# A change to a kernel

A Trainium2 kernel in raw Bass. Each change is traced through the code before it is run; then its result is given, and at the end why.

## The reference

~~~python
import numpy as np
import jax
import jax.numpy as jnp
def _softmax(x, axis=-1):
    return jax.nn.softmax(x, axis=axis)
def _gelu(x):
    return jax.nn.gelu(x, approximate=True)
def _silu(x):
    return jax.nn.silu(x)
def _sigmoid(x):
    return jax.nn.sigmoid(x)
def _layernorm(x, axis=-1, eps=1e-05):
    m = jnp.mean(x, axis=axis, keepdims=True)
    v = jnp.var(x, axis=axis, keepdims=True)
    return (x - m) / jnp.sqrt(v + eps)
def _scatter_add(tgt, idx, src, axis=0):
    return tgt.at[idx].add(src)
def _segment_sum(src, seg, n):
    return jax.ops.segment_sum(src, seg, n)
kernel_name = 'mk_adj_ffn_d1_adj_r2_af7ca8'
def setup_inputs(seed: int=0):
    np.random.seed(seed)
    _w = jnp.asarray
    def _rec_inputs():
        import jax
        import jax.numpy as jnp
        _gk = jax.random.key(seed)
        x = 7.22e-05 + 1 * jax.random.normal(jax.random.fold_in(_gk, 1), (16, 512, 128), jnp.float32)
        _w = (1.0 + jnp.arange(512, dtype=jnp.float32)) ** (-0.5)
        _w = _w / _w.mean()
        _pij = jnp.clip(0.00390625 * _w[:, None] * _w[None, :], 0.0, 1.0)
        _a = jax.random.uniform(jax.random.fold_in(_gk, 2), (16, 512, 512)) < _pij
        adj = _a.astype(jnp.int32)
        return (x, adj)
    x, adj = _rec_inputs()
    def _L0_gnn_setup():
        import jax, jax.numpy as jnp
        import numpy as np
        B, N, IN_F, OUT_F = (32, 512, 128, 128)
        ALPHA = 0.2
        NEG_INF = -9000000000000000.0
        key = jax.random.key(seed)
        k1, k2, k3, k4 = jax.random.split(key, 4)
        h = jax.random.normal(k1, (B, N, IN_F), dtype=jnp.float32)
        adj = jax.random.randint(k2, (B, N, N), 0, 2, dtype=jnp.int32)
        W = jax.random.normal(k3, (OUT_F, IN_F), dtype=jnp.float32) * 0.05
        a = jax.random.normal(k4, (1, 2 * OUT_F), dtype=jnp.float32) * 0.05
        return {'h': h, 'adj': adj, 'W': W, 'a': a}
    _L0_gnn_all = _L0_gnn_setup()
    _L0_gnn_in = {k: v for k, v in _L0_gnn_all.items() if k in ('W', 'a')}
    del _L0_gnn_all
    def _L0_ffn_setup():
        import math
        import jax, jax.numpy as jnp
        import numpy as np
        CAPACITY_FACTOR = 1.25
        TOP_K = 2
        LN_EPS = 1e-05
        def _layer_norm(x, gamma, beta):
            mu = jnp.mean(x, axis=-1, keepdims=True)
            var = jnp.var(x, axis=-1, keepdims=True)
            return (x - mu) * jax.lax.rsqrt(var + LN_EPS) * gamma + beta
        key = jax.random.key(seed)
        ks = jax.random.split(key, 4)
        B, S, D, F, E = (8, 2048, 128, 256, 8)
        x = jax.random.normal(ks[0], (B, S, D), dtype=jnp.float32)
        Wr = jax.random.normal(ks[1], (D, E), dtype=jnp.float32) / np.sqrt(D)
        br = jnp.zeros((E,), jnp.float32)
        W1 = jax.random.normal(ks[2], (E, D, F), dtype=jnp.float32) / np.sqrt(D)
        b1 = jnp.zeros((E, F), jnp.float32)
        W2 = jax.random.normal(ks[3], (E, F, D), dtype=jnp.float32) / np.sqrt(F)
        b2 = jnp.zeros((E, D), jnp.float32)
        gamma = jnp.ones((D,), jnp.float32)
        beta = jnp.zeros((D,), jnp.float32)
        return {'x': x, 'Wr': Wr, 'br': br, 'W1': W1, 'b1': b1, 'W2': W2, 'b2': b2, 'gamma': gamma, 'beta': beta}
    _L0_ffn_all = _L0_ffn_setup()
    _L0_ffn_in = {k: v for k, v in _L0_ffn_all.items() if k in ('Wr', 'br', 'W1', 'b1', 'W2', 'b2', 'gamma', 'beta')}
    del _L0_ffn_all
    return {'x': x, 'adj': adj, 'L0_gnn_W': _L0_gnn_in['W'], 'L0_gnn_a': _L0_gnn_in['a'], 'L0_ffn_Wr': _L0_ffn_in['Wr'], 'L0_ffn_br': _L0_ffn_in['br'], 'L0_ffn_W1': _L0_ffn_in['W1'], 'L0_ffn_b1': _L0_ffn_in['b1'], 'L0_ffn_W2': _L0_ffn_in['W2'], 'L0_ffn_b2': _L0_ffn_in['b2'], 'L0_ffn_gamma': _L0_ffn_in['gamma'], 'L0_ffn_beta': _L0_ffn_in['beta']}
def reference(x, adj, L0_gnn_W, L0_gnn_a, L0_ffn_Wr, L0_ffn_br, L0_ffn_W1, L0_ffn_b1, L0_ffn_W2, L0_ffn_b2, L0_ffn_gamma, L0_ffn_beta):
    import jax
    import jax.numpy as jnp
    def _L0_gnn_ref(h, adj, W, a):
        import jax, jax.numpy as jnp
        import numpy as np
        B, N, IN_F, OUT_F = (32, 512, 128, 128)
        ALPHA = 0.2
        NEG_INF = -9000000000000000.0
        Wh = jnp.einsum('bni,oi->bno', h, W)
        a1 = a[0, :OUT_F]
        a2 = a[0, OUT_F:]
        si = Wh @ a1
        sj = Wh @ a2
        e = jax.nn.leaky_relu(si[:, :, None] + sj[:, None, :], negative_slope=ALPHA)
        attention = jnp.where(adj > 0, e, NEG_INF)
        attention = jax.nn.softmax(attention, axis=-1)
        h_prime = jnp.einsum('bij,bjo->bio', attention, Wh)
        return jax.nn.elu(h_prime)
    def _L0_ffn_ref(x, Wr, br, W1, b1, W2, b2, gamma, beta):
        import math
        import jax, jax.numpy as jnp
        import numpy as np
        CAPACITY_FACTOR = 1.25
        TOP_K = 2
        LN_EPS = 1e-05
        def _layer_norm(x, gamma, beta):
            mu = jnp.mean(x, axis=-1, keepdims=True)
            var = jnp.var(x, axis=-1, keepdims=True)
            return (x - mu) * jax.lax.rsqrt(var + LN_EPS) * gamma + beta
        B, S, D = x.shape
        E = Wr.shape[1]
        N = B * S
        K = TOP_K
        logits = jnp.mean(x, axis=1) @ Wr + br
        routing_weights = jax.nn.softmax(logits, axis=-1)
        capacity = float(math.ceil(N * CAPACITY_FACTOR / E))
        expected_loads = routing_weights.sum(axis=0) * (N / B)
        scale = jnp.where(expected_loads > capacity, capacity / expected_loads, 1.0)
        routing_weights = jax.nn.softmax(routing_weights * scale, axis=-1)
        rw_tok = jnp.broadcast_to(routing_weights[:, None, :], (B, S, E)).reshape(N, E)
        top_w, top_i = jax.lax.top_k(rw_tok, K)
        top_w = jax.nn.softmax(top_w, axis=-1)
        xf = x.reshape(N, D)
        h = jax.nn.gelu(jnp.einsum('nd,edf->enf', xf, W1) + b1[:, None, :], approximate=False)
        y = jnp.einsum('enf,efd->end', h, W2) + b2[:, None, :]
        w_dense = jnp.zeros((N, E), x.dtype).at[jnp.arange(N)[:, None], top_i].add(top_w)
        out = jnp.einsum('ne,end->nd', w_dense, y).reshape(B, S, D)
        out = _layer_norm(out + x, gamma, beta)
        return out
    x = x + _L0_gnn_ref(_layernorm(x, axis=-1), adj, L0_gnn_W, L0_gnn_a)
    x = x + _L0_ffn_ref(_layernorm(x, axis=-1), L0_ffn_Wr, L0_ffn_br, L0_ffn_W1, L0_ffn_b1, L0_ffn_W2, L0_ffn_b2, L0_ffn_gamma, L0_ffn_beta)
    return x
_drawn_inputs = setup_inputs
def setup_inputs(seed=0):
    import zlib
    import numpy as np
    out = dict(_drawn_inputs(seed))
    spreads = {'L0_ffn_br': (0.0, 0.1),
     'L0_ffn_b1': (0.0, 0.381),
     'L0_ffn_b2': (0.0, 0.28),
     'L0_ffn_gamma': (1.0, 0.2),
     'L0_ffn_beta': (0.0, 0.1)}
    factors = {}
    for name, (base, spread) in spreads.items():
        noise = np.random.default_rng([zlib.crc32(name.encode()), seed]).standard_normal(out[name].shape)
        drawn = base * np.exp(spread * noise) if base else spread * noise
        out[name] = jnp.asarray(drawn.astype(out[name].dtype))
    for name, factor in factors.items():
        out[name] = (out[name] * factor).astype(out[name].dtype)
    return out
~~~

## The kernel

This version passes the check below. Parts that the changes do not touch are left out, as marked.

~~~python
from contextlib import ExitStack
import concourse.bass as bass
from concourse import mybir
F32 = mybir.dt.float32
F32R = mybir.dt.float32r
BF16 = mybir.dt.bfloat16
I32 = mybir.dt.int32
U32 = mybir.dt.uint32
ALU = mybir.AluOpType
ACT = mybir.ActivationFunctionType
AX_X = mybir.AxisListType.X
P = 128
# ... lines 13 to 16 left out
TOP_K = 2
def gat_moe_kernel(nc, x, adj, gnn_w, gnn_a, w_router, b_router, w1, b1, w2, b2, gamma, beta, out):
    B, N, D = x.shape
    E, _, F = w1.shape
    T = N // P
    FC = F // P
    KC = TOP_K * FC
    WHX = D + 3
    BANK = 512
    assert D == P and N == BANK and T * T == 16 and B % 2 == 0 and B >= 8 and KC == 4
    capacity = float(-(-int(B * N * CAPACITY_FACTOR) // E))
# ... lines 28 to 30 left out
    with ExitStack() as ctx:
        def sb(name, shape, dt=F32):
            return ctx.enter_context(nc.sbuf_tensor(name, shape, dt))
        def psum(name, shape, dt=F32):
            return ctx.enter_context(nc.psum_tensor(name, shape, dt))
        def sem(name):
            return ctx.enter_context(nc.semaphore(name))
# ... lines 38 to 43 left out
        idle_in = sb("idle_in", [P, N], BF16)
# ... lines 45 to 82 left out
        wr_sb = sb("wr_sb", [P, E])
        br_sb = sb("br_sb", [B, E])
        b1_sb = sb("b1_sb", [E, F])
        b2_sb = sb("b2_sb", [E, D])
        expert_iota = sb("expert_iota", [B, E])
        r_logit = sb("r_logit", [B, E])
        r_scaled = sb("r_scaled", [B, E])
        r_exp = sb("r_exp", [B, E])
        r_weight = sb("r_weight", [B, E])
        r_scale = sb("r_scale", [B, E])
# ... lines 93 to 98 left out
        onehot = sb("onehot", [B, TOP_K, E])
        w_diag = sb("w_diag", [B, B, TOP_K])
        onehot_t = sb("onehot_t", [E, B, TOP_K])
        w_dense_t = sb("w_dense_t", [E, B])
        top_exp = sb("top_exp", [B, 2])
        r_neg = sb("r_neg", [B, 1])
        gate_bc = sb("gate_bc", [P, B * TOP_K])
        b1_sel = sb("b1_sel", [P, FC, B * TOP_K])
        b2_rows = sb("b2_rows", [B, D])
        b2_spread = nc.dram_tensor("b2_spread", [B, D], F32, kind="Internal")
        w1_parts = sb("w1_parts", [P, E, 2, F], F32R)
        w2r = [sb(f"w2r{i}", [P, TOP_K, FC, D]) for i in range(2)]
        w2s = [sb(f"w2s{i}", [P, TOP_K, FC, D]) for i in range(2)]
# ... lines 112 to 117 left out
            h_exp = early("h_exp", [P, T * D])
            x1_part = early("x1_part", [P, T * D])
# ... lines 120 to 126 stand in the diff
                 for buf in (logit, prob_t) for q in range(T)]
        zs, zn, out_sb, zg = spare[0:2], spare[2:4], spare[4:6], spare[6]
# ... lines 129 to 132 left out
        lt_ps = [banks[:, 4, :], banks[:, 5, :]]
# ... lines 134 to 177 left out
        s_x2t_ps = sem("x2_transposed")
        s_x2t = sem("x2t_ready")
        s_rps = sem("router_psum")
        s_rdve = sem("router_vector")
        s_ract = sem("router_scalar")
# ... lines 183 to 189 stand in the diff
        s_x2e = sem("x2_last_tiles")
        s_x2f = sem("x2_before_last_ready")
# ... lines 192 to 198 stand in the diff
        s_hid_ps = sem("hidden_in_psum")
        s_hid = sem("hidden_ready")
# ... lines 201 to 216 left out
        s_store = [sem("out_stored0"), sem("out_stored1")]
        router_steps = {}
# ... lines 219 to 226 stand in the diff
            def load_x(b):
                if b >= 4:
                    sp.wait_ge(s_x[b % 4], 16 * (b // 4))
                sp.dma_start(x_all[:, b, :].rearrange("p (t d) -> p t d", t=T), x_dram[b]).then_inc(s_x[b % 4], 16)
            def load_small():
                sp.dma_start(beta_less_one[:], beta.rearrange("(a d) -> a d", a=1).to_broadcast([P, D])).then_inc(s_gb, 16)
                sp.dma_start(gamma_bc[:], gamma.rearrange("(a d) -> a d", a=1).to_broadcast([P, D])).then_inc(s_gb, 16)
                sp.dma_start(wr_sb[:], w_router).then_inc(s_rw, 16)
                sp.dma_start(br_sb[:], b_router.rearrange("(a e) -> a e", a=1).to_broadcast([B, E])).then_inc(s_rw, 16)
                sp.dma_start(b1_sb[:], b1).then_inc(s_rw, 16)
                sp.dma_start(b2_sb[:], b2).then_inc(s_rw, 16)
            sp.dma_start(gnn_w_sb[:], gnn_w).then_inc(s_gw, 16)
            sp.dma_start(a_src[:], gnn_a[0:1, 0:D].rearrange("a d -> d a")).then_inc(s_gw, 16)
            sp.dma_start(a_dst[:], gnn_a[0:1, D:2 * D].rearrange("a d -> d a")).then_inc(s_gw, 16)
            load_x(0)
            load_x(1)
            sp.wait_ge(s_adj[0], 16)
            load_x(2)
            load_x(3)
            for b in range(4, B):
                sp.wait_ge(s_mask, b - 3)
                load_x(b)
                if b == 5:
                    sp.dma_start(w1_parts[:, :, 1, :].bitcast(F32), w1.rearrange("e p f -> p e f")).then_inc(s_w1raw, 16)
# ... lines 251 to 262 stand in the diff
                    sp.wait_ge(s_w2, TOP_K * (b - 1))
                for k in range(TOP_K):
# ... lines 265 to 280 stand in the diff
                    sp.wait_ge(s_o, b + 1)
                    sp.dma_start(out_dram[b], out_sb[par].rearrange("p (t d) -> p t d", t=T)).then_inc(s_store[par], 16)
            sp.wait_ge(s_o, B - 1)
            sp.dma_start(out_dram[END], out_sb[0].rearrange("p (t d) -> p t d", t=T)).then_inc(s_store[0], 16)
            for t in range(T):
                sp.wait_ge(s_o_last, t + 1)
                sp.dma_start(out_dram[B - 1, :, t, :], out_sb[1][:, t * D:(t + 1) * D]).then_inc(s_out_last, 16)
            sp.wait_ge(s_out_last, 16 * T)
            sp.wait_ge(s_store[0], 16 * (B // 2))
            sp.wait_ge(s_store[1], 16 * (B // 2 - 1))
        @block.gpsimd
        def _(pool):
# ... lines 293 to 297 left out
            nc.gpsimd.iota(expert_iota[:], pattern=[[1, E]], base=0, channel_multiplier=0,
# ... lines 299 to 304 left out
            def norms(b):
                first, second = b < B, 0 <= b - NORM_LAG <= END
                kinds = slice(0 if first else 1, 2 if second else 1)
# ... lines 308 to 333 left out
            def scale_x2(b):
# ... lines 335 to 337 left out
                pool.wait_ge(s_n2, 2 * b + 2)
                for t in range(T):
# ... lines 340 to 350 stand in the diff
                nc.gpsimd.tensor_scalar(veps2[:, pair], mv2[:, pair, 1], LN_EPS, 1.0, ALU.add, ALU.mult).then_inc(s_n2e, 1)
                pool.wait_ge(s_n2e, 1 + 2 * i)
                nc.gpsimd.tensor_tensor(rstd2[:, pair], veps2[:, pair], minus_half[:, pair], ALU.pow).then_inc(s_n2e, 1)
            def step(n):
                if 0 <= n + 3 <= END + NORM_LAG:
                    norms(n + 3)
                if 0 <= n - 2 <= END:
# ... lines 358 to 364 left out
            load_adj(2)
            norms(2)
# ... lines 367 to 374 stand in the diff
            pool.wait_ge(s_gb, 32)
            nc.gpsimd.tensor_scalar(beta_less_one[:], beta_less_one[:], -1.0, 1.0, ALU.add, ALU.mult).then_inc(s_const, 1)
            pool.wait_ge(s_const, 4)
            pool.wait_ge(s_idx, 1)
            e = pool.value_load(top_idx[0:1, 1:2], min_val=0, max_val=E - 1)
            pool.wait_ge(s_w1lo, 4)
            nc.gpsimd.tensor_copy(w1_pair[0][:, 1], w1_parts[:, e]).then_inc(s_pick[1], 1)
# ... lines 382 to 390 stand in the diff
                if b >= 1:
                    pool.wait_ge(s_pch3, base)
# ... lines 393 to 399 left out
                pool.wait_ge(s_pch3, base + 3)
                nc.gpsimd.tensor_tensor(nb3[par][:], nm3[:], rstd3[par][:], ALU.mult).then_inc(s_pch3, 1)
# ... lines 402 to 407 stand in the diff
            pool.wait_ge(s_pch3, 4 * (B - 1))
            pool.wait_ge(s_zn, T * (b - 1))
# ... lines 410 to 417 left out
        def _(dve):
            nc.vector.memset(idle_in[:], 1.0).then_inc(s_dconst, 1)
# ... lines 420 to 427 left out
            nc.vector.tensor_scalar(gnn_w_centred[:], gnn_w_sb[:], w_mean[:, 0:1], None, ALU.subtract).then_inc(s_centre, 1)
            def stats1(b):
                dve.wait_ge(s_x[b % 4], 16 * (b // 4) + 16)
                if b >= 2:
                    dve.wait_ge(s_norm, 2 * (b - 1))
                for t in range(0, T, 2):
                    nc.vector.bn_stats(bn12[b % 2][:, 0, t:t + 2, :].rearrange("p t k -> p (t k)"),
                                       x_all[:, b, t * D:(t + 2) * D].rearrange("p (t d) -> p d t", t=2)).then_inc(s_bn1, 1)
            def make_mask(b):
                dve.wait_ge(s_adj[b % 2], 16 * (b // 2) + 16)
                nc.vector.tensor_scalar(mask[:], adj_sb[b % 2][:], 0.0, -MASKED, ALU.is_le, ALU.mult).then_inc(s_mask, 1)
            def masked_max(b, t):
                if t == 0:
                    dve.wait_ge(s_mask, b + 1)
                    dve.wait_ge(s_dst, b + 1)
                nc.vector.tensor_tensor_reduce(out=masked_dst[b % 2][:, t, :], in0=mask[:, t, :], in1=dst_ps, scale=1.0,
                                               scalar=-3e38, op0=ALU.add, op1=ALU.max,
                                               accum_out=dst_max[:, t:t + 1]).then_inc(s_md, 1)
            def shift_max(b):
                dve.wait_ge(s_md, T * b + T)
                nc.vector.tensor_tensor(z_max[:], whx[b % 3][:, :, 1], dst_max[:], ALU.add).then_inc(s_shift, 1)
            def shift_row(b):
                dve.wait_ge(s_shift, 4 * b + 1)
                nc.vector.scalar_tensor_tensor(out=row_max[:], in0=z_max[:], scalar=ALPHA, in1=z_max[:], op0=ALU.mult,
                                               op1=ALU.max).then_inc(s_shift, 1)
            def shift_low(b):
                dve.wait_ge(s_shift, 4 * b + 2)
                if b >= 1:
                    dve.wait_ge(s_leaky, T * b)
                nc.vector.scalar_tensor_tensor(out=shift_neg[:], in0=whx[b % 3][:, :, 1], scalar=ALPHA, in1=row_max[:],
                                               op0=ALU.mult, op1=ALU.subtract).then_inc(s_shift, 1)
            def shift_high(b):
                dve.wait_ge(s_shift, 4 * b + 2)
                nc.vector.tensor_tensor(shift_pos[b % 2][:], whx[b % 3][:, :, 1], row_max[:], ALU.subtract).then_inc(s_shift, 1)
            def logits(b, t):
                if t == 0:
                    dve.wait_ge(s_shift, 4 * b + 4)
                dve.wait_ge(s_leaky, T * b + t + 1)
                if b >= 1:
                    dve.wait_ge(s_lt, T * (b - 1) + t + 1)
                nc.vector.scalar_tensor_tensor(out=logit[:, t, :], in0=masked_dst[b % 2][:, t, :],
                                               scalar=shift_pos[b % 2][:, t:t + 1], in1=leaky[:, t, :],
                                               op0=ALU.add, op1=ALU.max).then_inc(s_logit, 1)
            def invert_sums(b):
                if b >= 1:
                    dve.wait_ge(s_hatt, T * b)
                dve.wait_ge(s_av, T * b + T)
                nc.vector.reciprocal(inv_sum[:], av_ps[:, :, D]).then_inc(s_inv, 1)
            def residual_pos(b):
                dve.wait_ge(s_hatt, T * b + T)
                nc.vector.scalar_tensor_tensor(out=x1_part[:], in0=h_att[:].rearrange("p t d -> p (t d)"), scalar=0.0,
                                               in1=x_all[:, b, :], op0=ALU.max, op1=ALU.add).then_inc(s_x1p, 1)
            def residual_neg(b):
                dve.wait_ge(s_hexp, b + 1)
                dve.wait_ge(s_x1p, b + 1)
                nc.vector.scalar_tensor_tensor(out=x1_all[:, b, :], in0=h_exp[:], scalar=1.0, in1=x1_part[:],
                                               op0=ALU.min, op1=ALU.add).then_inc(s_x1, 1)
            def stats2(b):
                dve.wait_ge(s_x1, b + 1)
                if b >= 2:
                    dve.wait_ge(s_n2, 2 * (b - 1))
                for t in range(0, T, 2):
                    nc.vector.bn_stats(bn12[(b + NORM_LAG) % 2][:, 1, t:t + 2, :].rearrange("p t k -> p (t k)"),
                                       x1_all[:, b, t * D:(t + 2) * D].rearrange("p (t d) -> p d t", t=2)).then_inc(s_bn2, 1)
            def scale_x2_last(t):
                tile = slice(t * D, (t + 1) * D)
# ... lines 494 to 499 stand in the diff
                if 0 <= n + 4 <= B - 1:
                    stats1(n + 4)
                if 0 <= n <= B - 1:
                    shift_low(n)
                if 0 <= n - 2 <= END:
                    stats2(n - 2)
                if 0 <= n <= B - 1:
                    shift_high(n)
                if 0 <= n + 1 <= B - 1:
                    masked_max(n + 1, 0)
                if 0 <= n <= B - 1:
                    logits(n, 0)
                if 0 <= n <= B - 1:
                    logits(n, 1)
                if 0 <= n - 1 <= END:
                    invert_sums(n - 1)
                if 0 <= n + 1 <= B - 1:
                    masked_max(n + 1, 1)
                if 0 <= n <= B - 1:
                    logits(n, 2)
                if 0 <= n + 1 <= B - 1:
                    masked_max(n + 1, 2)
                if 0 <= n <= B - 1:
                    logits(n, 3)
                if 0 <= n + 1 <= B - 1:
                    masked_max(n + 1, 3)
                if 0 <= n - 1 <= END:
                    residual_pos(n - 1)
                if 0 <= n + 1 <= B - 1:
                    shift_max(n + 1)
                if 0 <= n + 2 <= B - 1:
                    make_mask(n + 2)
                if 0 <= n + 1 <= B - 1:
                    shift_row(n + 1)
            stats1(0)
            stats1(1)
            make_mask(0)
            for t in range(T):
                masked_max(0, t)
            shift_max(0)
# ... lines 540 to 551 stand in the diff
            masked_max(1, 2)
# ... lines 553 to 562 stand in the diff
                    dve.wait_ge(s_hid_ps, KC * (b - 1))
                dve.wait_ge(s_hi, b + 1)
                nc.vector.tensor_tensor(x2t_lo[par][:], x2t_all[:, b, :], x2t_hi[par][:].bitcast(F32),
                                        ALU.subtract).then_inc(s_x2lo, 1)
# ... lines 567 to 572 left out
            def residual_pos_tile(t):
                b, tile = B - 1, slice(t * D, (t + 1) * D)
# ... lines 575 to 577 left out
            def residual_neg_tile(t):
                b, tile = B - 1, slice(t * D, (t + 1) * D)
# ... lines 580 to 583 left out
            def stats_tile(t):
                b, tile = B - 1, slice(t * D, (t + 1) * D)
# ... lines 586 to 591 left out
            residual_neg(END)
            stats2(END)
# ... lines 594 to 608 left out
            aggregate_tile(2)
            residual_neg_tile(3)
            stats_tile(3)
# ... lines 612 to 617 stand in the diff
                ins.then_inc(s_rdve, 1)
                dve.wait_ge(s_rdve, rc[0])
# ... lines 620 to 630 left out
            link(nc.vector.scalar_tensor_tensor(out=r_logit[:], in0=r_ps[0:B, 0:E], scalar=1.0 / N, in1=br_sb[:],
# ... lines 632 to 635 left out
            split_x2t_lo(0)
            dve.wait_ge(s_ract, 1)
# ... lines 638 to 643 stand in the diff
            link(nc.vector.tensor_tensor(r_scaled[:], r_weight[:], r_scale[:], ALU.mult))
            link(nc.vector.max(top_val[:], r_scaled[:]))
# ... lines 646 to 650 left out
            for k in range(TOP_K):
# ... lines 652 to 656 left out
            link(nc.vector.tensor_scalar(top_w[:, 0:1], top_exp[:, 1:2], 1.0, r_s2[:, 3:4], ALU.subtract, ALU.mult))
            router_steps["difference"] = rc[0]
            dve.wait_ge(s_rps, 4)
            link(nc.vector.tensor_copy(onehot_t[:], r_ps[0:E, 0:TOP_K * B].rearrange("e (k b) -> e b k", k=TOP_K)))
# ... lines 661 to 665 left out
            for k in range(TOP_K):
# ... lines 667 to 669 left out
            link(nc.vector.tensor_copy(b1_sel[:], r2_ps[:, 64:64 + FC * B * TOP_K].rearrange("p (c n) -> p c n", c=FC)))
            router_steps["selected"] = rc[0]
            dve.wait_ge(s_rps, 6)
            link(nc.vector.tensor_copy(gate_bc[:], r_ps[:, 64:64 + B * TOP_K]))
            router_steps["spread"] = rc[0]
            link(nc.vector.tensor_tensor(onehot_t[:], onehot_t[:],
                                         gate_bc[0:E].rearrange("e (b k) -> e b k", k=TOP_K), ALU.mult))
            link(nc.vector.tensor_tensor(w_dense_t[:], onehot_t[:, :, 0], onehot_t[:, :, 1], ALU.add))
            router_steps["dense"] = rc[0]
            dve.wait_ge(s_rps, 7)
# ... lines 680 to 687 stand in the diff
            def add_beta(b):
                par = b % 2
# ... lines 690 to 713 left out
            def scale_gamma(b):
                par = b % 2
                dve.wait_ge(s_zn, T * b + T)
                if b >= 1:
                    dve.wait_ge(s_o, b)
                nc.vector.tensor_tensor(zg.rearrange("p (t d) -> p t d", t=T), zn[par].rearrange("p (t d) -> p t d", t=T),
                                        gamma_bc[:].unsqueeze(1).to_broadcast([P, T, D]), ALU.mult).then_inc(s_zg, 1)
            def finish(b):
                par = b % 2
                if b >= 2:
                    dve.wait_ge(s_store[par], 16 * (b // 2))
                dve.wait_ge(s_zg, b + 1)
                dve.wait_ge(s_x1b, b + 1)
                nc.vector.tensor_tensor(out_sb[par], zg, x1_all[:, b, :], ALU.add).then_inc(s_o, 1)
            dve.wait_ge(s_gb, 32)
            dve.wait_ge(s_x2, T * END)
# ... lines 730 to 734 left out
            dve.wait_ge(s_b2mix[0], 16)
            dve.wait_ge(s_x2t_ps, B)
            add_b2(0)
            add_b2(1)
            def step2(n):
# ... lines 740 to 751 left out
                if 0 <= n - 1 <= END - 1:
                    scale_gamma(n - 1)
                if 0 <= n - 1 <= END - 1:
                    finish(n - 1)
            for n in range(B - 2):
                step2(n)
            def gamma_tile(t):
                par, tile = 1, slice(t * D, (t + 1) * D)
                nc.vector.scalar_tensor_tensor(out=zn[par][:, tile], in0=last_y_ps[t], scalar=mv3[par][:, t, 0:1],
                                               in1=gamma_bc[:], op0=ALU.subtract, op1=ALU.mult).then_inc(s_zg_last, 1)
            def out_tile(t):
                b, par, tile = B - 1, 1, slice(t * D, (t + 1) * D)
# ... lines 764 to 771 left out
            def last_stats(t):
                b, par = B - 1, (B - 1) % 2
                if t == 0:
                    dve.wait_ge(s_mv3, T * (B - 1))
                    dve.wait_ge(s_pch3, 4 * (b - 1))
                dve.wait_ge(s_y_last, t + 1)
# ... lines 778 to 791 stand in the diff
            gamma_tile(1)
            finish(END)
            last_stats(2)
# ... lines 795 to 797 left out
            last_stats(3)
# ... lines 799 to 804 left out
        def _(act):
            def copy_xnt(b):
                act.wait_ge(s_xt_ps, b + 1)
                if b >= 1:
                    act.wait_ge(s_wh_ps, b)
                nc.scalar.copy(xnt[:], tr_ps).then_inc(s_xt, 1)
            def copy_wh(b):
                act.wait_ge(s_wh_ps, b + 1)
                if b < 3:
                    act.wait_ge(s_dconst, 5)
                else:
                    act.wait_ge(s_av, T * (b - 2))
                    act.wait_ge(s_shift, 4 * (b - 2))
                act.wait_ge(s_norm, 2 * b + 2)
                for t in range(T):
                    nc.scalar.activation(whx[b % 3][:, t, 0:D + 2], wh_ps[:, t, 0:D + 2], ACT.Copy,
                                         scale=rstd12[b % 4][:, 0, t:t + 1]).then_inc(s_wh, 1)
            def leaky_part(b, t):
                if t == 0:
                    act.wait_ge(s_shift, 4 * b + 3)
                if b >= 1:
                    act.wait_ge(s_logit, T * (b - 1) + t + 1)
                nc.scalar.activation(leaky[:, t, :], masked_dst[b % 2][:, t, :], ACT.Identity,
                                     bias=shift_neg[:, t:t + 1], scale=ALPHA).then_inc(s_leaky, 1)
# ... lines 829 to 852 left out
            def probs(b, t):
                act.wait_ge(s_lt, T * b + t + 1)
                if b >= 1:
                    act.wait_ge(s_av, T * (b - 1) + t + 1)
                nc.scalar.activation(prob_t[:, t, :], lt_ps[t % 2], ACT.Exp).then_inc(s_prob, 1)
            def copy_x2t(b):
                act.wait_ge(s_x2t_ps, b + 1)
                nc.scalar.activation(x2t_all[:, b, :], tr_ps, ACT.Copy, accum_out=x2_sum[:, b:b + 1]).then_inc(s_x2t, 1)
            def scale_x2_before_last():
                b, c = END, END + NORM_LAG
                act.wait_ge(s_x1, b + 1)
                act.wait_ge(s_n2, 2 * b + 2)
                for t in range(T):
                    tile = slice(t * D, (t + 1) * D)
                    nc.scalar.activation(x_all[:, b, tile], x1_all[:, b, tile], ACT.Identity, bias=nb2[c % 2][:, t:t + 1],
                                         scale=rstd12[c % 4][:, 1, t:t + 1]).then_inc(s_x2f, 1)
            def split_w1_hi(part):
                es = slice(part * E // 4, (part + 1) * E // 4)
                act.wait_ge(s_w1raw, 16)
                nc.scalar.copy(w1_parts[:, es, 0, :], w1_parts[:, es, 1, :].bitcast(F32)).then_inc(s_w1hi, 1)
            def step(n):
                if 0 <= n - 1 <= END:
                    normalize(n - 1)
                if 0 <= n <= B - 1:
                    probs(n, 1)
                if 0 <= n - 1 <= END:
                    exp_h(n - 1)
                if 0 <= n + 2 <= B - 1:
                    copy_wh(n + 2)
                if 0 <= n <= B - 1:
                    probs(n, 2)
                if 0 <= n <= B - 1:
                    probs(n, 3)
                if 0 <= n + 1 <= B - 1:
                    leaky_part(n + 1, 0)
                if 0 <= n + 1 <= B - 1:
                    leaky_part(n + 1, 1)
                if 0 <= n - 2 <= END:
                    copy_x2t(n - 2)
                if 0 <= n + 1 <= B - 1:
                    leaky_part(n + 1, 2)
                if 0 <= n + 1 <= B - 1:
                    leaky_part(n + 1, 3)
                if 0 <= n + 3 <= B - 1:
                    copy_xnt(n + 3)
                if 0 <= n + 1 <= B - 1:
                    probs(n + 1, 0)
            def split_hi(b):
                par = b % 2
                if b >= 2:
                    act.wait_ge(s_hid_ps, KC * (b - 1))
                nc.scalar.copy(x2t_hi[par][:], x2t_all[:, b, :]).then_inc(s_hi, 1)
            copy_xnt(0)
            act.wait_ge(s_prep_ps, 1)
            nc.scalar.copy(wh_weights[:], dst_ps[:, 0:D + 2]).then_inc(s_prep, 1)
            copy_wh(0)
            copy_xnt(1)
            copy_wh(1)
            for t in range(T):
# ... lines 912 to 918 stand in the diff
            normalize(B - 2)
            probs(B - 1, 1)
            exp_h(B - 2)
            probs(B - 1, 2)
# ... lines 923 to 931 stand in the diff
            split_hi(0)
            split_hi(1)
# ... lines 934 to 936 left out
            act.wait_ge(s_x2t_ps, B)
            nc.scalar.copy(x2t_all[:, B - 1, :], tr_ps).then_inc(s_x2t, 1)
            act.wait_ge(s_idx, 1)
            e = act.value_load(top_idx[0:1, 0:1], min_val=0, max_val=E - 1)
            act.wait_ge(s_w1lo, 4)
            nc.scalar.copy(w1_pair[0][:, 0], w1_parts[:, e]).then_inc(s_pick[0], 1)
# ... lines 943 to 945 left out
            nc.scalar.activation(top_exp[:], top_val[:, 0:TOP_K], ACT.Exp, bias=r_neg[:]).then_inc(s_ract, 1)
# ... lines 947 to 950 left out
            def norm_z(b):
# ... lines 952 to 955 left out
                for t in range(T):
                    tile = slice(t * D, (t + 1) * D)
                    nc.scalar.activation(zn[par][:, tile], zs[par][:, tile], ACT.Identity, bias=nb3[par][:, t:t + 1],
                                         scale=rstd3[par][:, t:t + 1]).then_inc(s_zn, 1)
            def apply_gelu(b):
                par = b % 2
                if b >= 2:
                    act.wait_ge(s_y, b - 1)
                for kc in range(KC):
                    k, c = kc // FC, kc % FC
                    act.wait_ge(s_hid_ps, KC * b + kc + 1)
                    nc.scalar.activation(hidden[par][:, kc, :], hid_ps[kc], ACT.Gelu,
                                         bias=b1_sel[:, c, b * TOP_K + k:b * TOP_K + k + 1]).then_inc(s_hid, 1)
            def scale_w2(b):
# ... lines 970 to 973 left out
                for k in range(TOP_K):
                    nc.scalar.activation(w2s[par][:, k], w2r[par][:, k], ACT.Copy,
                                         scale=gate_bc[:, b * TOP_K + k:b * TOP_K + k + 1]).then_inc(s_w2, 1)
            act.wait_ge(s_rdve, router_steps["selected"])
            apply_gelu(0)
# ... lines 979 to 981 left out
            def step2(n):
                if 0 <= n + 1 <= B - 1:
                    apply_gelu(n + 1)
# ... lines 985 to 987 left out
                    scale_w2(n + 1)
                if 0 <= n - 1 <= END - 1:
# ... lines 990 to 1004 stand in the diff
                if b >= 1:
                    pe.wait_ge(s_xt, b)
# ... lines 1007 to 1010 left out
            def project(b):
                pe.wait_ge(s_xt, b + 1)
                if b >= 1:
                    pe.wait_ge(s_wh, T * b)
                for t in range(T):
                    last = nc.tensor.matmul(wh_ps[:, t, 0:D + 2], xnt[:, t * P:(t + 1) * P], wh_weights[:],
                                            start=True, stop=True)
                last.then_inc(s_wh_ps, 1)
# ... lines 1019 to 1026 left out
            def transpose_x2(b):
                if b == B - 1:
                    pe.wait_ge(s_x2e, T)
                elif b == END:
# ... lines 1031 to 1038 left out
                last.then_inc(s_x2t_ps, 1)
            def transpose_logits(b, t):
# ... lines 1041 to 1043 left out
                for c in range(T):
                    last = nc.tensor.transpose(lt_ps[t % 2][:, c * P:(c + 1) * P], logit[:, t, c * P:(c + 1) * P],
# ... lines 1046 to 1060 left out
            def step(n):
                if 0 <= n - 3 <= END:
# ... lines 1063 to 1071 left out
                if 0 <= n + 2 <= B - 1:
                    project(n + 2)
# ... lines 1074 to 1086 left out
            keep_busy(8)
# ... lines 1088 to 1096 left out
            project(0)
            keep_busy(5)
            spread_dst(0)
            transpose_x(1)
            keep_busy(2)
            project(1)
# ... lines 1103 to 1112 stand in the diff
            attend(0, 1)
            spread_dst(2)
            attend(0, 2)
# ... lines 1116 to 1127 left out
            def stay_warm(times):
                for _ in range(times):
                    nc.tensor.matmul(lt_ps[0], mask[:, 0, 0:P], mask[:, 1, :], start=True, stop=True)
            transpose_x2(B - 3)
            stay_warm(WARM[0])
            transpose_x2(B - 2)
            stay_warm(WARM[1])
# ... lines 1135 to 1143 left out
            nc.tensor.matmul(r_ps[0:B, 0:E], x2_sum[:], wr_sb[:], start=True, stop=True).then_inc(s_rps, 1)
            transpose_x2(B - 1)
            stay_warm(WARM[2])
            pe.wait_ge(s_rdve, router_steps["weighted"])
            nc.tensor.matmul(r2_ps[0:B, 0:E], ones[0:B, 0:B], r_weight[:], start=True, stop=True).then_inc(s_rps, 1)
            stay_warm(WARM[3])
            pe.wait_ge(s_rdve, router_steps["onehot"])
            for k in range(TOP_K):
                last = nc.tensor.transpose(r_ps[0:E, 16 * k:16 * k + B], onehot[:, k, :], ident[0:B, 0:B])
            last.then_inc(s_rps, 1)
            def select_b1():
                pe.wait_ge(s_rdve, router_steps["transposed"])
                oh = onehot_t[:].rearrange("e b k -> e (b k)")
                for c in range(FC):
                    last = nc.tensor.matmul(r2_ps[:, 64 + c * B * TOP_K:64 + (c + 1) * B * TOP_K],
                                            b1_sb[:, c * P:(c + 1) * P], oh, start=True, stop=True)
                last.then_inc(s_rps, 1)
            def spread_gates():
                pe.wait_ge(s_rdve, router_steps["gated"])
                nc.tensor.matmul(r_ps[:, 64:64 + B * TOP_K], ones[0:B, :], w_diag[:].rearrange("b c k -> b (c k)"),
# ... lines 1164 to 1166 left out
                nc.tensor.matmul(r2_ps[0:B, 128:128 + D], w_dense_t[:], b2_sb[:], start=True, stop=True).then_inc(s_rps, 1)
            def hidden_part(b, between=(None,) * KC):
# ... lines 1169 to 1175 stand in the diff
                    if first and c == 0:
                        pe.wait_ge(s_pick[k], 1)
# ... lines 1178 to 1184 stand in the diff
                                     stop=True).then_inc(s_hid_ps, 1)
                    if between[kc] is not None:
                        between[kc]()
            def out_part(b):
                par = b % 2
                pe.wait_ge(s_hid, KC * b + KC)
                pe.wait_ge(s_w2, TOP_K * b + TOP_K)
                if b >= 2:
                    pe.wait_ge(s_z, b - 1)
                for t in range(T):
                    for kc in range(KC):
                        last = nc.tensor.matmul(y_ps[par][:, t * D:(t + 1) * D], hidden[par][:, kc, t * P:(t + 1) * P],
                                                w2s[par][:, kc // FC, kc % FC, :], start=(kc == 0), stop=(kc == KC - 1))
# ... lines 1198 to 1200 left out
            def last_out_part():
# ... lines 1202 to 1207 left out
                pe.wait_ge(s_hid, KC * b + 1)
                last_residual(3)
                pe.wait_ge(s_w2, TOP_K * b + TOP_K)
                pe.wait_ge(s_hid, KC * b + KC)
                for t in range(T):
                    for kc in range(KC):
                        last = nc.tensor.matmul(last_y_ps[t], hidden[par][:, kc, t * P:(t + 1) * P],
                                                w2s[par][:, kc // FC, kc % FC, :], start=False, stop=(kc == KC - 1))
                    last.then_inc(s_y_last, 1)
            pe.wait_ge(s_x2t, B)
            hidden_part(0, (select_b1, spread_gates, mix_b2, None))
            def step2(n):
                if 0 <= n + 1 <= B - 1:
                    hidden_part(n + 1)
                if 0 <= n <= B - 1:
# ... lines 1223 to 1230 stand in the diff
_OUTS = [((16, 512, 128), 'float32')]
def kernel(**inputs):
# ... lines 1233 to 1242 left out
    for i, (shape, dtype) in enumerate(_OUTS):
# ... lines 1244 to 1248 left out
~~~

## The check

Each version is built for the chip and then run in the instruction-level simulator with its race detector on. The run must end, and the outputs must be finite and agree with the reference within bounds. A version can fail by a data race, a semaphore race, a deadlock, NaN or inf, wrong values, a read of memory that it has not written, or a refusal by the build. The simulator fills memory that was never written with NaN and refuses most reads of bytes that still belong to an earlier tile.

## Change 1, to the kernel above

~~~diff
--- before.py
+++ after.py
@@ -120,7 +120,7 @@
         b2_mix = sb("b2_mix", [P, B, D])
         x2t_hi = [sb(f"x2t_hi{i}", [P, N], F32R) for i in range(2)]
         x2t_lo = [sb(f"x2t_lo{i}", [P, N], F32R) for i in range(2)]
-        w1_pair = [sb(f"w1_pair{i}", [P, TOP_K, 2, F], F32R) for i in range(2)]
+        w1_pair = [sb(f"w1_pair{i}", [P, TOP_K, 2, F], F32R) for i in range(3)]
         masked_dst = [masked_even, masked_odd]
         hidden = [masked_even, leaky]
         spare = [buf[:].rearrange("p t (u n) -> p (t u) n", u=N // P)[:, q * T:(q + 1) * T, :].rearrange("p t d -> p (t d)")
@@ -183,7 +183,7 @@
         s_idx = sem("top_idx_ready")
         s_b2_row = sem("b2_rows_ready")
         s_b2_out = sem("b2_rows_spread")
-        s_b2mix = [sem("b2_mix_loaded0"), sem("b2_mix_loaded1")]
+        s_b2mix = [sem(f"b2_mix_loaded{i}") for i in range(3)]
         s_n2e = sem("norm2_end_chain")
         s_pick = [sem("first_w1_copied0"), sem("first_w1_copied1")]
         s_x1b = sem("x1b_ready")
@@ -192,7 +192,7 @@
         s_w1raw = sem("w1_raw_loaded")
         s_w1hi = sem("w1_high_parts_ready")
         s_w1lo = sem("w1_low_parts_ready")
-        s_w1 = [sem("w1_loaded0"), sem("w1_loaded1")]
+        s_w1 = [sem(f"w1_loaded{i}") for i in range(3)]
         s_w2r = [sem("w2_loaded0"), sem("w2_loaded1")]
         s_hi = sem("x2t_high_part_ready")
         s_x2lo = sem("x2t_low_part_ready")
@@ -219,8 +219,8 @@
         END = B - 2
         NORM_LAG = 5
         PAIRS = T // 2
-        WARM = (6, 2, 2, 7)
-        B2_FIRST = 4
+        WARM = (11, 3, 2, 7)
+        B2_PARTS = (0, 2, 5, B)
         block = ctx.enter_context(nc.Block())
         @block.sync
         def _(sp):
@@ -251,12 +251,11 @@
                 if b == 7:
                     load_small()
             def load_w1(b):
-                par = b % 2
-                if b >= 2:
-                    sp.wait_ge(s_hid_ps, KC * (b - 1))
+                if b >= 3:
+                    sp.wait_ge(s_hid_ps, KC * (b - 2))
                 for k in range(TOP_K):
                     e = sp.value_load(top_idx[b:b + 1, k:k + 1], min_val=0, max_val=E - 1)
-                    sp.dma_start(w1_pair[par][:, k].bitcast(F32), w1_parts[:, e].bitcast(F32)).then_inc(s_w1[par], 16)
+                    sp.dma_start(w1_pair[b % 3][:, k].bitcast(F32), w1_parts[:, e].bitcast(F32)).then_inc(s_w1[b % 3], 16)
             def load_w2(b):
                 par = b % 2
                 if b >= 2:
@@ -265,16 +264,15 @@
                     e = sp.value_load(top_idx[b:b + 1, k:k + 1], min_val=0, max_val=E - 1)
                     sp.dma_start(w2r[par][:, k, :, :], w2[e].rearrange("(c p) d -> p c d", p=P)).then_inc(s_w2r[par], 16)
             sp.wait_ge(s_w1lo, 4)
-            sp.wait_ge(s_x2t_ps, B)
             sp.wait_ge(s_idx, 1)
             load_w1(1)
             load_w2(0)
+            load_w1(2)
             load_w2(1)
-            load_w1(2)
-            load_w2(2)
             for n in range(B):
-                if 1 <= n < B - 2:
-                    load_w1(n + 2)
+                if n + 3 < B:
+                    load_w1(n + 3)
+                if n + 2 < B:
                     load_w2(n + 2)
                 if n >= 2:
                     b, par = n - 2, n % 2
@@ -340,11 +338,6 @@
                     tile = slice(t * D, (t + 1) * D)
                     nc.gpsimd.tensor_scalar(x_all[:, b, tile], x1_all[:, b, tile], rstd12[c % 4][:, 1, t:t + 1],
                                             nb2[c % 2][:, t:t + 1], ALU.mult, ALU.add).then_inc(s_x2, 1)
-            def split_w1_lo(part):
-                es = slice(part * E // 4, (part + 1) * E // 4)
-                pool.wait_ge(s_w1hi, part + 1)
-                nc.gpsimd.tensor_tensor(w1_parts[:, es, 1, :], w1_parts[:, es, 1, :].bitcast(F32),
-                                        w1_parts[:, es, 0, :].bitcast(F32), ALU.subtract).then_inc(s_w1lo, 1)
             def norm2_last_pair(i):
                 pair = slice(2 * i, 2 * i + 2)
                 pool.wait_ge(s_mv2, 2 * i + 2)
@@ -367,8 +360,6 @@
             load_adj(3)
             for n in range(B):
                 step(n)
-                if 5 <= n < 9:
-                    split_w1_lo(n - 5)
             norms(END + NORM_LAG)
             for i in range(PAIRS):
                 norm2_last_pair(i)
@@ -382,9 +373,12 @@
             pool.wait_ge(s_b2_row, 1)
             nc.gpsimd.dma_start(b2_spread[:, :], b2_rows[:]).then_inc(s_b2_out, 16)
             pool.wait_ge(s_b2_out, 16)
-            for i, part in enumerate((slice(0, B2_FIRST), slice(B2_FIRST, B))):
+            def load_b2(i):
+                part = slice(B2_PARTS[i], B2_PARTS[i + 1])
                 nc.gpsimd.dma_start(b2_mix[:, part, :], b2_spread[part, :].rearrange("(a b) d -> a b d", a=1).to_broadcast(
                     [P, part.stop - part.start, D])).then_inc(s_b2mix[i], 16)
+            load_b2(0)
+            load_b2(1)
             def norm3(b):
                 par = b % 2
                 base = 4 * b
@@ -402,6 +396,8 @@
             def step2(n):
                 if 0 <= n <= B - 1:
                     norm3(n)
+                if n == 0:
+                    load_b2(2)
             for n in range(B - 1):
                 step2(n)
             b, par = B - 1, (B - 1) % 2
@@ -494,6 +490,11 @@
                 dve.wait_ge(s_n2e, 2 + 2 * (t // 2))
                 nc.vector.tensor_scalar(x_all[:, B - 1, tile], x1_all[:, B - 1, tile], mv2[:, t, 0:1], rstd2[:, t:t + 1],
                                         ALU.subtract, ALU.mult).then_inc(s_x2e, 1)
+            def split_w1_lo(part):
+                es = slice(part * E // 4, (part + 1) * E // 4)
+                dve.wait_ge(s_w1hi, part + 1)
+                nc.vector.tensor_tensor(w1_parts[:, es, 1, :], w1_parts[:, es, 1, :].bitcast(F32),
+                                        w1_parts[:, es, 0, :].bitcast(F32), ALU.subtract).then_inc(s_w1lo, 1)
             def step(n):
                 if 0 <= n - 2 <= END:
                     residual_neg(n - 2)
@@ -540,12 +541,10 @@
             shift_row(0)
             shift_low(0)
             shift_high(0)
+            stats1(2)
             make_mask(1)
-            stats1(2)
-            stats1(3)
-            stats1(4)
+            logits(0, 0)
             masked_max(1, 0)
-            logits(0, 0)
             logits(0, 1)
             masked_max(1, 1)
             logits(0, 2)
@@ -553,10 +552,39 @@
             logits(0, 3)
             masked_max(1, 3)
             shift_max(1)
+            stats1(3)
+            shift_row(1)
+            shift_low(1)
+            shift_high(1)
             make_mask(2)
-            shift_row(1)
-            for n in range(1, B):
+            stats1(4)
+            stats1(5)
+            masked_max(2, 0)
+            logits(1, 0)
+            logits(1, 1)
+            invert_sums(0)
+            masked_max(2, 1)
+            logits(1, 2)
+            masked_max(2, 2)
+            logits(1, 3)
+            masked_max(2, 3)
+            residual_pos(0)
+            shift_max(2)
+            make_mask(3)
+            shift_row(2)
+            for n in range(2, B - 1):
                 step(n)
+            residual_neg(END - 1)
+            shift_low(B - 1)
+            stats2(END - 1)
+            shift_high(B - 1)
+            logits(B - 1, 0)
+            logits(B - 1, 1)
+            invert_sums(END)
+            logits(B - 1, 2)
+            logits(B - 1, 3)
+            split_w1_lo(0)
+            residual_pos(END)
             def split_x2t_lo(b):
                 par = b % 2
                 if b >= 2:
@@ -612,6 +640,8 @@
             aggregate_tile(3)
             for t in range(T):
                 scale_x2_last(t)
+            split_w1_lo(1)
+            split_w1_lo(2)
             rc = [0]
             def link(ins):
                 rc[0] += 1
@@ -638,6 +668,7 @@
             link(nc.vector.reciprocal(r_s1[:, 3:4], r_s1[:, 2:3]))
             link(nc.vector.tensor_scalar(r_weight[:], r_exp[:], r_s1[:, 3:4], None, ALU.mult))
             router_steps["weighted"] = rc[0]
+            split_w1_lo(3)
             dve.wait_ge(s_rps, 3)
             link(nc.vector.reciprocal(r_scale[:], r2_ps[0:B, 0:E]))
             link(nc.vector.tensor_scalar(r_scale[:], r_scale[:], capacity / N, 1.0, ALU.mult, ALU.min))
@@ -680,8 +711,8 @@
             nc.vector.tensor_copy(b2_rows[:], r2_ps[0:B, 128:128 + D]).then_inc(s_b2_row, 1)
             def add_b2(b):
                 par = b % 2
-                if b == B2_FIRST:
-                    dve.wait_ge(s_b2mix[1], 16)
+                if b in B2_PARTS[1:3]:
+                    dve.wait_ge(s_b2mix[B2_PARTS.index(b)], 16)
                 nc.vector.tensor_tensor(x_all[:, b, :].rearrange("p (t d) -> p t d", t=T),
                                         x_all[:, b, :].rearrange("p (t d) -> p t d", t=T),
                                         b2_mix[:, b, :].unsqueeze(1).to_broadcast([P, T, D]), ALU.add).then_inc(s_x2b, 1)
@@ -778,14 +809,14 @@
                 nc.vector.bn_stats(bn3[:, t, :], last_y_ps[t]).then_inc(s_bn3_last, 1)
                 dve.wait_ge(s_bn3_last, t + 1)
                 nc.vector.bn_aggr(mv3[par][:, t, :], bn3[:, t, :]).then_inc(s_mv3_last, 1)
+            scale_gamma(END - 1)
+            finish(END - 1)
             sum_z(END)
             stats3(END)
             aggregate3(END)
-            scale_gamma(END - 1)
-            finish(END - 1)
             last_stats(0)
+            last_stats(1)
             scale_gamma(END)
-            last_stats(1)
             dve.wait_ge(s_zg, END)
             dve.wait_ge(s_mv3_last, 2)
             gamma_tile(0)
@@ -912,7 +943,15 @@
                 leaky_part(0, t)
             copy_xnt(2)
             probs(0, 0)
-            for n in range(B - 1):
+            copy_wh(2)
+            probs(0, 1)
+            probs(0, 2)
+            probs(0, 3)
+            for t in range(T):
+                leaky_part(1, t)
+            copy_xnt(3)
+            probs(1, 0)
+            for n in range(1, B - 1):
                 step(n)
                 if 4 <= n < 8:
                     split_w1_hi(n - 4)
@@ -923,9 +962,9 @@
             probs(B - 1, 3)
             last_normalize(0)
             last_normalize(1)
-            copy_x2t(B - 3)
             last_normalize(2)
             last_normalize(3)
+            copy_x2t(B - 3)
             scale_x2_before_last()
             copy_x2t(B - 2)
             act.wait_ge(s_logit, T * B)
@@ -990,15 +1029,15 @@
                     norm_z(n - 1)
             for n in range(B - 2):
                 step2(n)
+            apply_gelu(B - 1)
             scale_w2(B - 1)
             norm_z(END - 1)
-            apply_gelu(B - 1)
             norm_z(END)
         @block.tensor
         def _(pe):
-            def keep_busy(times):
+            def keep_busy(times, unread=lt_ps[0]):
                 for _ in range(times):
-                    nc.tensor.matmul(lt_ps[0], idle_in[:, 0:P], idle_in[:], start=True, stop=True)
+                    nc.tensor.matmul(unread, idle_in[:, 0:P], idle_in[:], start=True, stop=True)
             def transpose_x(b):
                 if b >= 5:
                     pe.wait_ge(s_x2t, b - 4)
@@ -1103,10 +1142,11 @@
             keep_busy(5)
             spread_dst(1)
             transpose_x(2)
-            keep_busy(8)
+            keep_busy(5)
             transpose_logits(0, 0)
+            keep_busy(3, lt_ps[1])
+            project(2)
             transpose_logits(0, 1)
-            project(2)
             transpose_logits(0, 2)
             attend(0, 0)
             transpose_logits(0, 3)
@@ -1169,7 +1209,7 @@
                 par = b % 2
                 first = b == 0
                 if not first:
-                    pe.wait_ge(s_w1[par], 32 * (b // 2) + 32 * par)
+                    pe.wait_ge(s_w1[b % 3], 32 * (b // 3) + (32 if b % 3 else 0))
                 pe.wait_ge(s_x2lo, b + 1)
                 for kc in range(KC):
                     k, c = kc // FC, kc % FC
@@ -1178,7 +1218,7 @@
                     if b >= 1:
                         pe.wait_ge(s_hid, KC * (b - 1) + kc + 1)
                     columns = slice(c * P, (c + 1) * P)
-                    hi, lo = w1_pair[par][:, k, 0, columns], w1_pair[par][:, k, 1, columns]
+                    hi, lo = w1_pair[b % 3][:, k, 0, columns], w1_pair[b % 3][:, k, 1, columns]
                     nc.tensor.matmul(hid_ps[kc], lo, x2t_hi[par][:], start=True, stop=False)
                     nc.tensor.matmul(hid_ps[kc], hi, x2t_lo[par][:], start=False, stop=False)
                     nc.tensor.matmul(hid_ps[kc], hi, x2t_hi[par][:], start=False,
@@ -1223,8 +1263,8 @@
                     out_part(n)
             for n in range(B - 2):
                 step2(n)
+            hidden_part(B - 1)
             out_part(B - 2)
-            hidden_part(B - 1)
             last_out_part()
 _INS = ['x', 'adj', 'L0_gnn_W', 'L0_gnn_a', 'L0_ffn_Wr', 'L0_ffn_br', 'L0_ffn_W1', 'L0_ffn_b1', 'L0_ffn_W2', 'L0_ffn_b2',
         'L0_ffn_gamma', 'L0_ffn_beta']
~~~

### Trace

1. The diff in order.
   - `w1_pair`, `s_w1` and `s_b2mix` go from two entries to three.
   - `WARM` becomes (11, 3, 2, 7), and `B2_PARTS` = (0, 2, 5, 16) replaces `B2_FIRST`.
   - SP: `load_w1` indexes by `b % 3`, the wait `s_x2t_ps, B` goes, and the load order changes.
   - Pool: `split_w1_lo` leaves, and `load_b2` is in three parts.
   - DVE: gains `split_w1_lo`, a new prologue, an unrolled last `step`, and a tail reorder.
   - ACT: step 0 is unrolled, `copy_x2t(B - 3)` moves, and `apply_gelu(B - 1)` moves.
   - PE: `keep_busy` takes a target, `project(2)` moves, `hidden_part` uses `b % 3`, and the last two parts swap.

2. Does the count on `s_w1` match? Batch 0 is filled by `s_pick` copies, not DMAs. `hidden_part` waits for `32 * (b // 3) + (32 if b % 3 else 0)`.
   - b=1: 32 on sem 1, one batch loaded.
   - b=3: 32 on sem 0, its first DMA batch.
   - b=4: 64 on sem 1, from batches 1 and 4.
   - b=15: 160 on sem 0, from batches 3, 6, 9, 12 and 15, five times 32.

   All are exact.

3. Can `load_w1` overwrite weights in use, or mix completions on one semaphore? `load_w1(b)` waits `s_hid_ps >= KC * (b - 2)`. For b=3 that is 4, so hidden 0 has finished with slot 0. For b=15 it is 52, so hidden 12 has finished. Hidden b-3 had itself waited for the full previous count, so two loads on one semaphore are never in flight together across batches. That meets the Trainium skill's DMA page, which says that a partial count with two DMAs in flight proves nothing.

4. Does the SP order block? At n=0 `load_w1(3)` needs hidden 0 and `load_w2(2)` needs `s_w2 >= 2`. Neither needs a store. At n=12 `load_w1(15)` needs `s_hid_ps` 52, then the store of batch 10 waits on `s_o`. At n=13 `load_w2(15)` needs `s_w2` 28, from `scale_w2(13)`. No cycle appears.

5. What did the removed `sp.wait_ge(s_x2t_ps, B)` protect? `h_exp` and `x1_part` come from a helper `early` in a deeper block, so `w1_pair` may reuse their bytes. Their readers are `residual_pos` and `residual_neg` on DVE, ahead of the router, and `s_idx` comes from the router chain. The PE's last `transpose_x2` reads `x_all`, not `w1_pair`. Pool already writes `w1_pair[0]` behind `s_idx` and `s_w1lo` alone. The full list of `early` buffers is left out. Could slot 2 land on one that `stay_warm(WARM[3])` still reads, namely `mask`? The printed lines do not show it, and the old wait did not cover that call either.

6. `w1_pair` adds 2*2*256*4 = 4 KiB per partition. The total cannot be formed from the printed lines, and part may overlay the early area.

7. `split_w1_lo` on DVE: part p waits `s_w1hi >= p + 1`, from ACT at n = 4 to 7. DVE calls parts 0, 1, 2 and 3 once each, so `s_w1lo` reaches 4 from one engine. Part 3 runs after "weighted", before `dve.wait_ge(s_rps, 3)`. PE does not need it for that signal. SP, Pool and ACT all wait for 4 before copying an expert out of `w1_parts`. The call does not touch `rc`, so the `link` counts hold. An SBUF subtract into F32R is legal on VectorE.

8. b2: `add_b2(2)` uses index 1 and `add_b2(5)` index 2, each waiting 16. `load_b2(2)` follows `norm3(0)`, whose inputs come from the batch-0 statistics, before DVE reaches `add_b2(5)`. Parts 0:2, 2:5 and 5:16 cover all batches.

9. DVE prologue.
   - `make_mask(1)` follows `shift_max(0)`, which waited `s_md >= 4`, so the old mask has been read.
   - `logits(0,0)` needs `s_shift` 4 and `s_leaky` 1, both available.
   - `masked_max(2,0)` rewrites `masked_dst[0]`. All `logits(0,*)` precede it on DVE and each waited for its leaky part; it waits `s_mask` 3, raised by `make_mask(2)` behind them on DVE, which covers their reads.
   - `stats1(5)` needs `s_norm >= 8`, from norms(3), whose `stats1(3)` is now earlier in the same queue.
   - The unrolled n=1 and n=15 bodies match `step` call for call, apart from the inserted split.

10. PE and ACT start: is there a cycle through `project(2)`? It needs `s_xt` 3 and `s_wh` 8. ACT issues `copy_xnt(2)` before `probs(0,0)`, and `copy_wh(1)` earlier still. Then `copy_wh(2)` waits `s_wh_ps` 3, which `project(2)` gives before `transpose_logits(0,1)`. `probs(0,1)` follows, then `attend(0,1)`, then `spread_dst(2)`, which lets `masked_max(2,0)` go. The chain only moves forward.

11. `keep_busy(3, lt_ps[1])`: bank 4 holds the logits that `probs(0,0)` reads. The dummy matmuls go to bank 5, whose first real contents are written by the same engine later, in `transpose_logits(0,1)`. The Trainium skill's PSUM page says that engine pairs on one bank × quadrant collide, and banks 4 and 5 differ. `idle_in` was already used for earlier `keep_busy` calls.

12. `copy_x2t(B - 3)` now follows `last_normalize(3)`. The printed PE lines place `transpose_x2(B - 3)` after the block holding the last attends. The body of `last_normalize` is left out, and nothing printed ties it to that copy. The larger `WARM` values repeat writes to `lt_ps[0]` at the same points.

13. Tail: `hidden_part(15)` precedes `out_part(14)`. It needs `s_hid` 57 to 60 from gelu 14, and `s_x2lo` 16. `apply_gelu(15)` needs `s_y >= 14`, from `out_part(13)`, so `hidden[1]` is free. `out_part(14)` reads `hidden[0]` and `w2s[0]`, untouched by batch 15. `scale_gamma(13)` needs `norm_z(13)`, which ACT reaches after gelu 15 and `scale_w2(15)`; neither needs later DVE work. `finish(13)` needs `s_store[1]` 96, six odd stores through batch 11, which SP issues at n=13.

14. `scale_gamma(END)` now follows `last_stats(1)`. `gamma_tile(0)` writes `zn[1]` behind `s_zg >= 14`, so `scale_gamma(13)` has read it. `last_stats(1)` waits for `s_y_last` 2, which depends on `s_hid` 64 and `s_w2` 32, both reachable without DVE.

15. No printed line yields a failure. The riskiest new access is the early DMA into the third `w1_pair` slot. Reuse is closed by `sp.wait_ge(s_hid_ps, KC * (b - 2))`, and the first fill by `sp.wait_ge(s_idx, 1)`. The remaining doubt is the unseen early-buffer overlay and the 4 KiB of space. A pass is forecast.

Verdict before the run: it passes the check (chance of passing: 83 in 100).

### Result

The version passed the check. It also gave the right result on a Trainium2 chip.

## Why change 1 passed

A near version produced NaN or inf:

~~~text
NonfiniteError: dt.float32@banks_set+2048:[[4096, 128], [1, 512]]_acted has 65536 nonfinite elements, 100%
~~~

From that version to this one:

~~~diff
--- before.py
+++ after.py
@@ -1036,7 +1036,7 @@
         @block.tensor
         def _(pe):
-            def keep_busy(times):
+            def keep_busy(times, unread=lt_ps[0]):
                 for _ in range(times):
-                    nc.tensor.matmul(lt_ps[0], idle_in[:, 0:P], idle_in[:], start=True, stop=True)
+                    nc.tensor.matmul(unread, idle_in[:, 0:P], idle_in[:], start=True, stop=True)
             def transpose_x(b):
                 if b >= 5:
@@ -1145,5 +1145,5 @@
             keep_busy(5)
             transpose_logits(0, 0)
-            keep_busy(3)
+            keep_busy(3, lt_ps[1])
             project(2)
             transpose_logits(0, 1)
~~~

The easiest place to break was the new filler between `transpose_logits(0, 0)` and `project(2)`. `transpose_logits(0, 0)` leaves logits in `lt_ps[0]`, bank 4, for ACT's `probs(0, 0)`. The filler has no wait on `s_prob`, so it may run before ACT has read them. `keep_busy(3, lt_ps[1])` sends it to bank 5. Bank 5's first printed reader is `probs(0, 1)`, which waits `s_lt` 2. That comes from `transpose_logits(0, 1)`, later in the PE queue, and the skill page says that matmuls complete in program order.

The near version called `keep_busy(3)`, which writes `lt_ps[0]`. `idle_in` is all ones, so with 128 contraction rows each element becomes 128, and exp(128) exceeds the fp32 maximum. The message fits. Offset 2048 is 4 × 512 fp32, bank 4, and 128 × 512 = 65536 elements are nonfinite, 100%, in a value marked `_acted`. That the activation is `probs(0, 0)` is likely, as no instruction is named.

In the kernel before the change `keep_busy(8)` stood wholly before `transpose_logits(0, 0)`, so nothing overwrote pending logits. The deciding rule is from the code: an unread PSUM result must not be a filler's target. The skill's bank × quadrant rule adds that PE writes beside an ACT read of bank 4 would collide; no chip run of the near version is shown.

The trace in hindsight. The forecast was right. Step 11 decided it: dummy writes go to bank 5 while bank 4 holds the logits.

Step 5 is false in "behind `s_idx` and `s_w1lo` alone": Pool also waits `s_gb` 32 and `s_const` 4 first. It is also false in "Their readers are `residual_pos` and `residual_neg`": `residual_pos` writes `x1_part` and reads neither buffer, and `residual_neg` is the printed reader of both. Step 9 is false in "The unrolled n=1 and n=15 bodies match `step` call for call": for n=1, `stats1(5)` now follows `shift_low(1)` and `shift_high(1)`, where `step(1)` ran it first. The n=15 body matches.

Step 12 is a guess: the lines holding the last attends are left out. Steps 5 and 6 also rested on the unseen early buffers. The pass settles the build's space doubt and shows no overlay fault in the runs made.

To carry over. When warm-up matmuls are moved past a producer, check whether their PSUM target holds a result still waiting for its reader, and that the bank used instead is rewritten on the same queue before its own reader is released.
